# A change to a kernel

A Trainium2 kernel in raw Bass. Each change is traced through the code before it is run; then its result is given, and at the end why.

## The inputs

From the reference program:

~~~python
kernel_name = 'mk_adaln_ffn_d1_seqx_r4_23ee62'
~~~

The reference program's inputs, by name, type and shape:

~~~text
x: float32 [2, 1024, 256]
cond_256: float32 [2, 64]
L0_cond_q_right: float32 [4, 64]
L0_cond_spectral_gate: float32 [1, 1, 1, 64]
L0_ffn_Wr: float32 [8, 256]
L0_ffn_W1: float32 [8, 256, 1024]
L0_ffn_b1: float32 [8, 1024]
L0_ffn_W2: float32 [8, 1024, 256]
L0_ffn_b2: float32 [8, 256]
~~~

## The kernel

This version passes the check below.

~~~python
from contextlib import ExitStack
import numpy as np
import concourse.bass as bass
from concourse import mybir
F32 = mybir.dt.float32
F32R = mybir.dt.float32r
ALU = mybir.AluOpType
ACT = mybir.ActivationFunctionType
AX = mybir.AxisListType
P = 128
EPS = 1e-8
def rotation_terms():
    w, x, y, z = range(4)
    B = [[(w, 1), (x, 1), (y, 1), (z, 1)],
         [(x, -1), (w, 1), (z, -1), (y, 1)],
         [(y, -1), (z, 1), (w, 1), (x, -1)],
         [(z, -1), (y, -1), (x, 1), (w, 1)]]
    J = [[0, -1, -1, -1], [1, 0, -1, 1], [1, 1, 0, -1], [1, -1, 1, 0]]
    component = np.zeros((4, 4, 4), int)
    sign = np.zeros((4, 4, 4), np.float32)
    for o in range(4):
        for c in range(4):
            terms = [B[o][c]] + [(B[k][c][0], J[o][k] * B[k][c][1]) for k in range(4) if k != o]
            for t, (q, s) in enumerate(terms):
                component[o, c, t], sign[o, c, t] = q, s
    return component, sign
def adaln_ffn(nc, x, quat_rows, router_rows, W1, W2, b2, out):
    n_batch, n_seq, C = x.shape
    n_experts, _, F = W1.shape
    E7 = n_experts - 1
    LANES = C // 4
    BLOCK = 512
    N_BLOCKS = n_batch * n_seq // BLOCK
    LAST = N_BLOCKS - 1
    TT = BLOCK // P
    SQ = 32
    QUADS = P // SQ
    KC = C // P
    FT = F // P
    SLOTS = 4
    LAG = 2
    NE = n_experts
    N_QUAT = 4 + 16 + 1
    WARM_UP = 5
    CHUNK = 2 * P
    N_CHUNKS = F // CHUNK
    W2_TILES = 2
    assert C == KC * P == CHUNK and KC == 2 and FT == 2 * N_CHUNKS and N_CHUNKS == 4
    x_blocks = x.rearrange("a (b p j) c -> (a b) p j c", p=P, j=TT)
    x_squares = x.rearrange("a (b t n) (q c) -> (a b) q t n c", t=SQ, n=QUADS * TT, q=QUADS)
    out_blocks = out.rearrange("a (b p j) c -> (a b) p j c", p=P, j=TT)
    with ExitStack() as ctx:
        def sb(name, shape, dt=F32):
            return ctx.enter_context(nc.sbuf_tensor(name, shape, dt))
        def sem(name):
            return ctx.enter_context(nc.semaphore(name))
        ident = sb("ident", [P, P])
        lane_eye = sb("lane_eye", [P, SQ])
        quats = sb("quats", [P, KC * N_QUAT + 16])
        lane_quats = quats[:, 0:KC * N_QUAT].rearrange("p (k n) -> p k n", k=KC)
        left_terms = lane_quats[:, :, 0:4]
        right_terms = lane_quats[:, :, 4:20]
        gate = lane_quats[:, :, 20:21]
        signs = quats[:, KC * N_QUAT:]
        squares = sb("squares", [P, KC, 2 + 1 + 4 + 1])
        norms = sb("norms", [P, 2, KC])
        inv_norms = sb("inv_norms", [P, 2, KC])
        minus_half = sb("minus_half", [P, 2, KC])
        signed = sb("signed", [P, KC, 16])
        terms = sb("terms", [P, KC * 4, 4])
        M = sb("M", [P, KC, 4])
        gated = sb("gated", [P, KC, 4])
        inv_both = sb("inv_both", [P, KC])
        scaled = sb("scaled", [P, KC * 4])
        R = sb("R", [P, KC * 4, SQ])
        small_rows = sb("small_rows", [FT, C + P])
        wr_cols = sb("wr_cols", [P, KC, NE])
        b1_cols = sb("b1_cols", [P, FT])
        w1_raw = sb("w1_raw", [P, KC, F])
        b2_all = sb("b2_all", [P, C])
        w2 = sb("w2", [P, FT, C])
        w1_hi = sb("w1_hi", [P, KC, F], F32R)
        w1_lo = sb("w1_lo", [P, KC, F], F32R)
        wr_hi_lo = sb("wr_hi_lo", [P, KC, QUADS, SQ], F32R)
        w2_parts = sb("w2_parts", [P, FT, 2, C], F32R)
        x_in = sb("x_in", [P, TT, C])
        x_sq = sb("x_sq", [P, QUADS * TT, LANES])
        xT = sb("xT", [P, KC, BLOCK])
        xT_hi = [sb(f"xT_hi{i}", [P, KC, BLOCK], F32R) for i in range(2)]
        xT_lo = [sb(f"xT_lo{i}", [P, KC, BLOCK], F32R) for i in range(2)]
        h_all = sb("h_all", [P, SLOTS, BLOCK])
        h_hi = sb("h_hi", [P, SLOTS, BLOCK], F32R)
        h_lo = sb("h_lo", [P, SLOTS, BLOCK], F32R)
        logits_hi_lo = sb("logits_hi_lo", [P, TT, SQ])
        logits = sb("logits", [P, TT, NE])
        logit_max = sb("logit_max", [P, TT])
        shifted = sb("shifted", [P, TT, NE])
        e_const = sb("e_const", [P, 1])
        exps = sb("exps", [P, TT, NE])
        exp_sum = sb("exp_sum", [P, TT])
        inv_sum = sb("inv_sum", [P, TT])
        prob = sb("prob", [P, TT])
        rest = sb("rest", [P, TT, C])
        part = sb("part", [P, TT, C])
        y = sb("y", [P, TT, C])
        warm = sb("warm", [P, 1])
        acc = [ctx.enter_context(nc.psum_tensor(f"acc{j}", [P, 512], F32)) for j in range(TT)]
        acc_high = [bank[:, 0:C] for bank in acc]
        acc_low = [bank[:, C:2 * C] for bank in acc]
        pre = [ctx.enter_context(nc.psum_tensor(f"pre{i}", [P, 512], F32)) for i in range(2)]
        lT_bank = ctx.enter_context(nc.psum_tensor("lT_bank", [P, 512], F32))
        extra = ctx.enter_context(nc.psum_tensor("extra", [P, 512], F32))
        logitsT = lT_bank[:, :].rearrange("p (j s t) -> p j s t", j=TT, s=QUADS)
        xT_ps = acc[2:]
        wrT_ps = pre[1][:, 0:KC * NE].rearrange("p (k e) -> p k e", k=KC)
        b1_ps = pre[1][:, 32:32 + FT]
        wr_ps = pre[1][:, 64:64 + KC * NE].rearrange("p (k e) -> p k e", k=KC)
        fold_banks = [bank[:, :].rearrange("p (k f) -> p k f", k=KC) for bank in (acc[0], acc[1], lT_bank, extra)]
        q_loaded = sem("q_loaded")
        small_loaded = sem("small_loaded")
        first_x_loaded = [sem(f"first_x_loaded{i}") for i in range(2)]
        w1_loaded = [sem(f"w1_loaded{i}") for i in range(N_CHUNKS)]
        w2_loaded = [sem(f"w2_loaded{i}") for i in range(FT // W2_TILES)]
        b2_loaded = sem("b2_loaded")
        x_loaded = sem("x_loaded")
        x_sq_loaded = sem("x_sq_loaded")
        stored = sem("stored")
        warm_zeroed = sem("warm_zeroed")
        zeroed = sem("zeroed")
        ident_ready = sem("ident_ready")
        consts_ready = sem("consts_ready")
        wr_padded = sem("wr_padded")
        step = sem("step")
        norms_ready = sem("norms_ready")
        inv_norms_ready = sem("inv_norms_ready")
        R_ready = sem("R_ready")
        small_transposed = sem("small_transposed")
        small_copied = sem("small_copied")
        folded = sem("folded")
        wr_folded = sem("wr_folded")
        wr_hi_ready = sem("wr_hi_ready")
        wr_lo_ready = sem("wr_lo_ready")
        w1_hi_ready = sem("w1_hi_ready")
        w1_lo_ready = sem("w1_lo_ready")
        w2_hi_ready = sem("w2_hi_ready")
        w2_lo_ready = sem("w2_lo_ready")
        first_x_turned = sem("first_x_turned")
        x_turned = sem("x_turned")
        xT_hi_ready = sem("xT_hi_ready")
        xT_lo_ready = sem("xT_lo_ready")
        logitsT_done = sem("logitsT_done")
        logits_turned = sem("logits_turned")
        logits_summed = sem("logits_summed")
        max_ready = sem("max_ready")
        shifted_ready = sem("shifted_ready")
        exps_ready = sem("exps_ready")
        sum_ready = sem("sum_ready")
        inv_sum_ready = sem("inv_sum_ready")
        prob_ready = sem("prob_ready")
        rest_ready = sem("rest_ready")
        pre_done = sem("pre_done")
        h_hi_ready = sem("h_hi_ready")
        h_ready = sem("h_ready")
        h_lo_ready = sem("h_lo_ready")
        acc_done = sem("acc_done")
        tile_done = sem("tile_done")
        part_ready = sem("part_ready")
        y_ready = sem("y_ready")
        block = ctx.enter_context(nc.Block())
        def chunk(i):
            return slice(i * CHUNK, (i + 1) * CHUNK)
        def store(engine, j):
            engine.wait_ge(y_ready, TT * LAST + j + 1)
            engine.dma_start(out_blocks[LAST, :, j, :], y[:, j, :]).then_inc(stored, 16)
        @block.sync
        def _(sp):
            sp.dma_start(quats[:, :], quat_rows).then_inc(q_loaded, 16)
            for i in range(2):
                tiles = slice(i * TT // 2, (i + 1) * TT // 2)
                sp.dma_start(x_in[:, tiles, :], x_blocks[0, :, tiles, :]).then_inc(first_x_loaded[i], 16)
            w1_rows = W1[E7].rearrange("(p k) f -> p k f", p=P)
            for i in range(N_CHUNKS):
                sp.dma_start(w1_raw[:, :, chunk(i)], w1_rows[:, :, chunk(i)]).then_inc(w1_loaded[i], 16)
            w2_tiles = W2[E7].rearrange("(t p) c -> p t c", p=P)
            for i in range(FT // W2_TILES):
                tiles = slice(i * W2_TILES, (i + 1) * W2_TILES)
                sp.dma_start(w2[:, tiles, :], w2_tiles[:, tiles, :]).then_inc(w2_loaded[i], 16)
            def load_squares(b):
                for q in range(QUADS):
                    sp.dma_start(x_sq[q * SQ:(q + 1) * SQ, :, :], x_squares[b, q]).then_inc(x_sq_loaded, 16)
            load_squares(1)
            sp.dma_start(b2_all[:, :], b2[E7:E7 + 1, :].to_broadcast([P, C])).then_inc(b2_loaded, 16)
            for b in range(N_BLOCKS):
                if b > 0:
                    sp.wait_ge(y_ready, TT * b)
                    sp.dma_start(out_blocks[b - 1], y[:, :, :]).then_inc(stored, 16)
                if b + 2 < N_BLOCKS:
                    sp.wait_ge(x_turned, KC * (b + 1))
                    load_squares(b + 2)
                if b < LAST:
                    sp.wait_ge(rest_ready, TT * (b + 1))
                    sp.dma_start(x_in[:, :, :], x_blocks[b + 1]).then_inc(x_loaded, 16)
            for j in range(0, TT, 2):
                store(sp, j)
            sp.wait_ge(stored, 16 * (LAST + TT))
        @block.gpsimd
        def _(pool):
            nc.gpsimd.memset(ident[:, :], 0.0).then_inc(zeroed, 1)
            pool.wait_ge(zeroed, 1)
            nc.gpsimd.affine_select(out=ident[:, :], in_=ident[:, :], compare_op=ALU.not_equal, fill=1.0,
                                    base=0, pattern=[[-1, P]], channel_multiplier=1).then_inc(ident_ready, 1)
            nc.gpsimd.memset(minus_half[:, :, :], -0.5).then_inc(consts_ready, 1)
            nc.gpsimd.memset(e_const[:, :], float(np.e)).then_inc(consts_ready, 1)
            nc.gpsimd.memset(wr_hi_lo[:, :, :, :].bitcast(F32), 0.0).then_inc(wr_padded, 1)
            pool.wait_ge(consts_ready, 2)
            pool.wait_ge(norms_ready, 2)
            nc.gpsimd.tensor_tensor(inv_norms[:, :, :], norms[:, :, :], minus_half[:, :, :],
                                    ALU.pow).then_inc(inv_norms_ready, 1)
            for b in range(N_BLOCKS):
                pool.wait_ge(max_ready, b + 1)
                nc.gpsimd.tensor_tensor(shifted[:, :, :], logits[:, :, :],
                                        logit_max[:, :].unsqueeze(2).to_broadcast([P, TT, NE]),
                                        ALU.subtract).then_inc(shifted_ready, 1)
                pool.wait_ge(shifted_ready, b + 1)
                nc.gpsimd.tensor_tensor(exps[:, :, :], e_const[:, :].unsqueeze(2).to_broadcast([P, TT, NE]),
                                        shifted[:, :, :], ALU.pow).then_inc(exps_ready, 1)
        @block.scalar
        def _(act):
            act.dma_start(small_rows[:, :], router_rows).then_inc(small_loaded, 16)
            act.wait_ge(warm_zeroed, 1)
            nc.scalar.activation(warm[:, :], warm[:, :], ACT.Gelu)
            def split_x(b, k):
                if b == 0:
                    act.wait_ge(first_x_turned, k + 1)
                else:
                    act.wait_ge(x_turned, KC * (b - 1) + k + 1)
                nc.scalar.activation(xT_hi[b % 2][:, k, :], xT_ps[k][:, :] if b == 0 else xT[:, k, :],
                                     ACT.Copy).then_inc(xT_hi_ready, 1)
            def split_w1(i):
                act.wait_ge(folded, i + 1)
                nc.scalar.activation(w1_hi[:, :, chunk(i)], fold_banks[i], ACT.Copy).then_inc(w1_hi_ready, 1)
            def split_router():
                act.wait_ge(wr_folded, 1)
                act.wait_ge(wr_padded, 1)
                nc.scalar.activation(wr_hi_lo[:, :, :, 0:NE],
                                     wr_ps.unsqueeze(2).to_broadcast([P, KC, QUADS, NE]),
                                     ACT.Copy).then_inc(wr_hi_ready, 1)
            def gelu(b, f):
                act.wait_ge(pre_done, FT * b + f + 1)
                if f >= SLOTS:
                    act.wait_ge(acc_done, (FT - 1) * b + f + 1 - SLOTS)
                elif b > 0 and f == SLOTS - 1:
                    act.wait_ge(tile_done, TT * b)
                elif b > 0:
                    act.wait_ge(acc_done, (FT - 1) * (b - 1) + FT + f + 1 - SLOTS)
                s = f % SLOTS
                nc.scalar.activation(h_hi[:, s, :], pre[f % 2][:, :], ACT.Gelu,
                                     bias=b1_cols[:, f:f + 1]).then_inc(h_hi_ready, 1)
                nc.scalar.activation(h_all[:, s, :], pre[f % 2][:, :], ACT.Gelu,
                                     bias=b1_cols[:, f:f + 1]).then_inc(h_ready, 1)
            for k in range(KC):
                split_x(0, k)
            split_w1(0)
            split_w1(1)
            split_router()
            act.wait_ge(small_copied, 2)
            for b in range(N_BLOCKS):
                for f in range(FT):
                    gelu(b, f)
                    if b == 0 and f < 2:
                        split_w1(2 + f)
                    if f == 4 and b < LAST:
                        for k in range(KC):
                            split_x(b + 1, k)
            for j in range(1, TT, 2):
                store(act, j)
        @block.vector
        def _(dve):
            nc.vector.memset(warm[:, :], 0.0).then_inc(warm_zeroed, 1)
            nc.vector.memset(squares[:, :, :], EPS).then_inc(step, 1)
            dve.wait_ge(ident_ready, 1)
            nc.vector.tensor_reduce(lane_eye[:, :], ident[:, :].rearrange("p (o l) -> p l o", l=SQ),
                                    AX.X, ALU.add).then_inc(step, 1)
            dve.wait_ge(q_loaded, 16)
            dve.wait_ge(step, 2)
            nc.vector.tensor_tensor(squares[:, :, 0:2], left_terms[:, :, 0:2], left_terms[:, :, 0:2],
                                    ALU.mult).then_inc(step, 1)
            nc.vector.tensor_tensor(squares[:, :, 3:7], right_terms[:, :, ::4], right_terms[:, :, ::4],
                                    ALU.mult).then_inc(step, 1)
            nc.vector.tensor_tensor(signed[:, :, :], right_terms, signs.unsqueeze(1).to_broadcast([P, KC, 16]),
                                    ALU.mult).then_inc(step, 1)
            dve.wait_ge(step, 4)
            nc.vector.tensor_reduce(norms[:, 0, :], squares[:, :, 0:3], AX.X, ALU.add).then_inc(norms_ready, 1)
            nc.vector.tensor_reduce(norms[:, 1, :], squares[:, :, 3:8], AX.X, ALU.add).then_inc(norms_ready, 1)
            dve.wait_ge(step, 5)
            for k in range(KC):
                nc.vector.tensor_tensor(terms[:, 4 * k:4 * k + 4, :],
                                        signed[:, k, :].rearrange("p (c t) -> p c t", t=4),
                                        left_terms[:, k, :].unsqueeze(1).to_broadcast([P, 4, 4]),
                                        ALU.mult).then_inc(step, 1)
            dve.wait_ge(step, 7)
            nc.vector.tensor_reduce(M[:, :, :].rearrange("p k c -> p (k c)"), terms[:, :, :],
                                    AX.X, ALU.add).then_inc(step, 1)
            dve.wait_ge(step, 8)
            nc.vector.tensor_tensor(gated[:, :, :], M[:, :, :], gate.to_broadcast([P, KC, 4]),
                                    ALU.mult).then_inc(step, 1)
            dve.wait_ge(inv_norms_ready, 1)
            nc.vector.tensor_tensor(inv_both[:, :], inv_norms[:, 0, :], inv_norms[:, 1, :],
                                    ALU.mult).then_inc(step, 1)
            dve.wait_ge(step, 10)
            nc.vector.tensor_tensor(scaled[:, :].rearrange("p (k c) -> p k c", k=KC), gated[:, :, :],
                                    inv_both[:, :].unsqueeze(2).to_broadcast([P, KC, 4]),
                                    ALU.mult).then_inc(step, 1)
            dve.wait_ge(step, 11)
            nc.vector.tensor_tensor(R[:, :, :], lane_eye[:, :].unsqueeze(1).to_broadcast([P, KC * 4, SQ]),
                                    scaled[:, :].unsqueeze(2).to_broadcast([P, KC * 4, SQ]),
                                    ALU.mult).then_inc(R_ready, 1)
            dve.wait_ge(small_transposed, 1)
            nc.vector.tensor_copy(wr_cols[:, :, :], wrT_ps).then_inc(small_copied, 1)
            nc.vector.tensor_copy(b1_cols[:, :], b1_ps).then_inc(small_copied, 1)
            def split_x(b, k):
                dve.wait_ge(xT_hi_ready, KC * b + k + 1)
                nc.vector.tensor_tensor(xT_lo[b % 2][:, k, :], xT_ps[k][:, :] if b == 0 else xT[:, k, :],
                                        xT_hi[b % 2][:, k, :].bitcast(F32), ALU.subtract).then_inc(xT_lo_ready, 1)
            def split_w1(i):
                dve.wait_ge(w1_hi_ready, i + 1)
                nc.vector.tensor_tensor(w1_lo[:, :, chunk(i)], fold_banks[i], w1_hi[:, :, chunk(i)].bitcast(F32),
                                        ALU.subtract).then_inc(w1_lo_ready, 1)
            def split_router():
                dve.wait_ge(wr_hi_ready, 1)
                nc.vector.tensor_tensor(wr_hi_lo[:, :, :, NE:2 * NE],
                                        wr_ps.unsqueeze(2).to_broadcast([P, KC, QUADS, NE]),
                                        wr_hi_lo[:, :, :, 0:NE].bitcast(F32), ALU.subtract).then_inc(wr_lo_ready, 1)
            def split_w2(i):
                tiles = slice(i * W2_TILES, (i + 1) * W2_TILES)
                dve.wait_ge(w2_loaded[i], 16)
                nc.vector.tensor_copy(w2_parts[:, tiles, 0, :], w2[:, tiles, :]).then_inc(w2_hi_ready, 1)
                dve.wait_ge(w2_hi_ready, i + 1)
                nc.vector.tensor_tensor(w2_parts[:, tiles, 1, :], w2[:, tiles, :],
                                        w2_parts[:, tiles, 0, :].bitcast(F32), ALU.subtract).then_inc(w2_lo_ready, 1)
            def turn_x(b):
                dve.wait_ge(x_sq_loaded, 16 * QUADS * b)
                for k in range(KC):
                    nc.vector.transpose(xT[:, k, :].rearrange("p (j t s) -> p j s t", j=TT, s=QUADS),
                                        x_sq[:, :, k::KC].rearrange("p (s j) c -> p j s c", j=TT)
                                        ).then_inc(x_turned, 1)
            def low_hidden(b, f):
                s = f % SLOTS
                dve.wait_ge(h_ready, FT * b + f + 1)
                nc.vector.tensor_tensor(h_lo[:, s, :], h_all[:, s, :], h_hi[:, s, :].bitcast(F32),
                                        ALU.subtract).then_inc(h_lo_ready, 1)
            def logits_of(b):
                dve.wait_ge(logitsT_done, b + 1)
                for s in range(QUADS):
                    rows = slice(s * SQ, (s + 1) * SQ)
                    nc.vector.transpose(logits_hi_lo[rows, :, :], logitsT[rows, :, s, :]).then_inc(logits_turned, 1)
                dve.wait_ge(logits_turned, QUADS * (b + 1))
                nc.vector.tensor_reduce(logits[:, :, :],
                                        logits_hi_lo[:, :, 0:2 * NE].rearrange("p j (h e) -> p j e h", h=2),
                                        AX.X, ALU.add).then_inc(logits_summed, 1)
                dve.wait_ge(logits_summed, b + 1)
                nc.vector.tensor_reduce(logit_max[:, :], logits[:, :, :], AX.X, ALU.max).then_inc(max_ready, 1)
            def probability(b):
                dve.wait_ge(exps_ready, b + 1)
                nc.vector.tensor_reduce(exp_sum[:, :], exps[:, :, :], AX.X, ALU.add).then_inc(sum_ready, 1)
                dve.wait_ge(sum_ready, b + 1)
                nc.vector.reciprocal(inv_sum[:, :], exp_sum[:, :]).then_inc(inv_sum_ready, 1)
                dve.wait_ge(inv_sum_ready, b + 1)
                nc.vector.tensor_tensor(prob[:, :], exps[:, :, E7], inv_sum[:, :], ALU.mult).then_inc(prob_ready, 1)
                dve.wait_ge(prob_ready, b + 1)
            def bias_and_x(b, j):
                if b == 0:
                    dve.wait_ge(b2_loaded, 16)
                    dve.wait_ge(first_x_loaded[j * 2 // TT], 16)
                else:
                    dve.wait_ge(x_loaded, 16 * b)
                nc.vector.scalar_tensor_tensor(
                    out=rest[:, j, :], in0=b2_all[:, :], scalar=prob[:, j:j + 1], in1=x_in[:, j, :],
                    op0=ALU.mult, op1=ALU.add).then_inc(rest_ready, 1)
            def finish(b):
                if b > 0:
                    dve.wait_ge(stored, 16 * b)
                dve.wait_ge(rest_ready, TT * (b + 1))
                for j in range(TT):
                    dve.wait_ge(tile_done, TT * b + j + 1)
                    more = rest
                    if b < LAST:
                        nc.vector.scalar_tensor_tensor(
                            out=part[:, j, :], in0=acc_low[j], scalar=prob[:, j:j + 1], in1=rest[:, j, :],
                            op0=ALU.mult, op1=ALU.add).then_inc(part_ready, 1)
                        dve.wait_ge(part_ready, TT * b + j + 1)
                        more = part
                    nc.vector.scalar_tensor_tensor(
                        out=y[:, j, :], in0=acc_high[j], scalar=prob[:, j:j + 1], in1=more[:, j, :],
                        op0=ALU.mult, op1=ALU.add).then_inc(y_ready, 1)
            for k in range(KC):
                split_x(0, k)
            split_w1(0)
            split_w1(1)
            split_router()
            split_w2(0)
            for b in range(N_BLOCKS):
                if b > 0:
                    finish(b - 1)
                low_hidden(b, 0)
                if b == 0:
                    split_w1(2)
                    split_w2(1)
                    low_hidden(b, 1)
                    split_w1(3)
                    logits_of(b)
                else:
                    logits_of(b)
                    low_hidden(b, 1)
                low_hidden(b, 2)
                if b == 0:
                    split_w2(2)
                    low_hidden(b, 3)
                if b < LAST:
                    turn_x(b + 1)
                if b == 0:
                    split_w2(3)
                else:
                    low_hidden(b, 3)
                low_hidden(b, 4)
                if b < LAST:
                    for k in range(KC):
                        split_x(b + 1, k)
                probability(b)
                bias_and_x(b, 0)
                bias_and_x(b, 1)
                low_hidden(b, 5)
                bias_and_x(b, 2)
                bias_and_x(b, 3)
                low_hidden(b, 6)
                low_hidden(b, 7)
            finish(LAST)
        @block.tensor
        def _(pe):
            pe.wait_ge(ident_ready, 1)
            for _ in range(WARM_UP):
                nc.tensor.matmul(lT_bank[:, 0:P], ident[:, :], ident[:, :], start=True, stop=True)
            pe.wait_ge(small_loaded, 16)
            for k in range(KC):
                nc.tensor.transpose(wrT_ps[:, k, :], small_rows[:, k:C:KC], ident[0:NE, 0:NE])
            nc.tensor.transpose(b1_ps, small_rows[:, C:C + P], ident[0:FT, 0:FT]).then_inc(small_transposed, 1)
            channels = x_in[:, :, :].rearrange("p j (m k) -> p j k m", k=KC)
            for i in range(2):
                pe.wait_ge(first_x_loaded[i], 16)
                for k in range(KC):
                    for j in range(i * TT // 2, (i + 1) * TT // 2):
                        last = nc.tensor.transpose(xT_ps[k][:, j * P:(j + 1) * P], channels[:, j, k], ident[:, :])
                    if i == 1:
                        last.then_inc(first_x_turned, 1)
            def fold(i):
                pe.wait_ge(w1_loaded[i], 16)
                for k in range(KC):
                    last = nc.tensor.matmul(fold_banks[i][:, k, :], R[:, 4 * k:4 * k + 4, :], w1_raw[:, k, chunk(i)],
                                            start=True, stop=True)
                last.then_inc(folded, 1)
            def fold_router():
                pe.wait_ge(small_copied, 2)
                for k in range(KC):
                    last = nc.tensor.matmul(wr_ps[:, k, :], R[:, 4 * k:4 * k + 4, :], wr_cols[:, k, :],
                                            start=True, stop=True)
                last.then_inc(wr_folded, 1)
            def router(b):
                if b == 0:
                    pe.wait_ge(wr_lo_ready, 1)
                    pe.wait_ge(w1_lo_ready, 3)
                else:
                    pe.wait_ge(logits_turned, QUADS * b)
                pe.wait_ge(xT_lo_ready, KC * (b + 1))
                for k in range(KC):
                    for part_of_x in (xT_hi, xT_lo):
                        last = nc.tensor.matmul(lT_bank[:, :], wr_hi_lo[:, k, :, :], part_of_x[b % 2][:, k, :],
                                                start=(k == 0 and part_of_x is xT_hi),
                                                stop=(k == KC - 1 and part_of_x is xT_lo))
                last.then_inc(logitsT_done, 1)
            def very_first_product():
                cols = slice(0, P)
                hi, lo = xT_hi[0], xT_lo[0]
                pe.wait_ge(w1_hi_ready, 1)
                for k in range(KC):
                    pe.wait_ge(xT_hi_ready, k + 1)
                    nc.tensor.matmul(pre[0][:, :], w1_hi[:, k, cols], hi[:, k, :], start=(k == 0), stop=False)
                for k in range(KC):
                    pe.wait_ge(xT_lo_ready, k + 1)
                    nc.tensor.matmul(pre[0][:, :], w1_hi[:, k, cols], lo[:, k, :], start=False, stop=False)
                pe.wait_ge(w1_lo_ready, 1)
                for k in range(KC):
                    last = nc.tensor.matmul(pre[0][:, :], w1_lo[:, k, cols], hi[:, k, :],
                                            start=False, stop=(k == KC - 1))
                last.then_inc(pre_done, 1)
            def first_product(b, f):
                if b == 0 and f == 1:
                    pe.wait_ge(wr_lo_ready, 1)
                elif b == 0 and f % 2 == 0:
                    pe.wait_ge(w1_lo_ready, f // 2 + 1)
                if not (b == 0 and f < 2):
                    pe.wait_ge(h_ready, FT * b + f - 1)
                bank = pre[f % 2]
                cols = slice(f * P, (f + 1) * P)
                hi, lo = xT_hi[b % 2], xT_lo[b % 2]
                steps = [(w1_hi, hi, 0), (w1_hi, lo, 0), (w1_hi, hi, 1), (w1_hi, lo, 1), (w1_lo, hi, 0), (w1_lo, hi, 1)]
                for n, (w, part_of_x, k) in enumerate(steps):
                    last = nc.tensor.matmul(bank[:, :], w[:, k, cols], part_of_x[:, k, :],
                                            start=(n == 0), stop=(n == len(steps) - 1))
                last.then_inc(pre_done, 1)
            def high(b, f, j):
                rows = h_hi[:, f % SLOTS, j * P:(j + 1) * P]
                if b < LAST:
                    nc.tensor.matmul(acc[j][:, :], rows, w2_parts[:, f, :, :], start=(f == 0), stop=False)
                else:
                    nc.tensor.matmul(acc_high[j], rows, w2_parts[:, f, 0, :], start=(f == 0), stop=False)
                    nc.tensor.matmul(acc_high[j], rows, w2_parts[:, f, 1, :], start=False, stop=False)
            def low(b, f, j):
                return nc.tensor.matmul(acc_high[j], h_lo[:, f % SLOTS, j * P:(j + 1) * P], w2_parts[:, f, 0, :],
                                        start=False, stop=(f == FT - 1))
            def second_product(b, f):
                if b == 0 and f % W2_TILES == 0:
                    pe.wait_ge(w2_lo_ready, f // W2_TILES + 1)
                pe.wait_ge(h_hi_ready, FT * b + f + 1)
                if f == FT - 1:
                    pe.wait_ge(h_lo_ready, FT * b + f + 1)
                    for j in range(TT):
                        high(b, f, j)
                        low(b, f, j).then_inc(tile_done, 1)
                    return
                for j in range(TT):
                    if f == 0 and b > 0:
                        pe.wait_ge(y_ready, TT * (b - 1) + j + 1)
                    high(b, f, j)
                pe.wait_ge(h_lo_ready, FT * b + f + 1)
                for j in range(TT):
                    last = low(b, f, j)
                last.then_inc(acc_done, 1)
            pe.wait_ge(R_ready, 1)
            fold(0)
            fold_router()
            fold(1)
            for b in range(N_BLOCKS):
                for f in range(FT):
                    if b == 0 and f == 0:
                        very_first_product()
                    else:
                        first_product(b, f)
                    if b == 0 and f < 2:
                        fold(2 + f)
                    if b == 0 and f == LAG:
                        router(0)
                    if b > 0 and f == 0:
                        second_product(b - 1, FT - 1)
                    if f >= LAG:
                        second_product(b, f - LAG)
                second_product(b, FT - 2)
                if b < LAST:
                    router(b + 1)
            second_product(LAST, FT - 1)
def kernel(**inputs):
    import concourse.bacc as _bacc
    from concourse.bass_utils import run_bass_kernel_spmd as _run
    q_right = np.asarray(inputs["L0_cond_q_right"])
    n_quat, lanes = q_right.shape
    n_experts, hidden = inputs["L0_ffn_b1"].shape
    component, sign = rotation_terms()
    by_lane = [np.reshape(a, (-1, lanes // 2, 2)) for a in
               (inputs["cond_256"], q_right, inputs["L0_cond_spectral_gate"])]
    left, right, gate = [a.transpose(1, 2, 0) for a in by_lane]
    quat_rows = np.concatenate([np.concatenate(
        [left[:, :, [0, 1, 1, 1]], right[:, :, component[o].reshape(16)], gate], axis=2) for o in range(n_quat)])
    sign_rows = np.repeat(sign.reshape(n_quat, 16), lanes // 2, axis=0)
    arrays = {
        "x": inputs["x"],
        "quat_rows": np.concatenate([quat_rows.reshape(P, -1), sign_rows], axis=1),
        "router_rows": np.concatenate([inputs["L0_ffn_Wr"],
                                       np.reshape(inputs["L0_ffn_b1"][n_experts - 1], (hidden // P, P))], axis=1),
        "W1": inputs["L0_ffn_W1"],
        "W2": inputs["L0_ffn_W2"],
        "b2": inputs["L0_ffn_b2"],
    }
    arrays = {name: np.ascontiguousarray(a) for name, a in arrays.items()}
    nc = _bacc.Bacc("TRN2", target_bir_lowering=False, num_devices=1)
    args = [nc.dram_tensor(f"in_{name}", a.shape, mybir.dt.from_np(a.dtype), kind="ExternalInput").ap()
            for name, a in arrays.items()]
    out = nc.dram_tensor("out", arrays["x"].shape, F32, kind="ExternalOutput").ap()
    adaln_ffn(nc, *args, out)
    r = _run(nc, [{f"in_{name}": a for name, a in arrays.items()}], core_ids=[0])
    return r.results[0]["out"]
~~~

## The check

Each version is built for the chip and then run in the instruction-level simulator with its race detector on. The run must end, and the outputs must be finite and agree with the reference within bounds. A version can fail by a data race, a semaphore race, a deadlock, NaN or inf, wrong values, a read of memory that it has not written, or a refusal by the build. The simulator fills memory that was never written with NaN and refuses most reads of bytes that still belong to an earlier tile.

## Change 1, to the kernel above

~~~diff
--- before.py
+++ after.py
@@ -41,7 +41,7 @@
     LAG = 2
     NE = n_experts
     N_QUAT = 4 + 16 + 1
-    WARM_UP = 5
+    WARM_UP = 6
     CHUNK = 2 * P
     N_CHUNKS = F // CHUNK
     W2_TILES = 2
@@ -70,8 +70,7 @@
         terms = sb("terms", [P, KC * 4, 4])
         M = sb("M", [P, KC, 4])
         gated = sb("gated", [P, KC, 4])
-        inv_both = sb("inv_both", [P, KC])
-        scaled = sb("scaled", [P, KC * 4])
+        R_raw = sb("R_raw", [P, KC * 4, SQ])
         R = sb("R", [P, KC * 4, SQ])
         small_rows = sb("small_rows", [FT, C + P])
         wr_cols = sb("wr_cols", [P, KC, NE])
@@ -103,7 +102,8 @@
         rest = sb("rest", [P, TT, C])
         part = sb("part", [P, TT, C])
         y = sb("y", [P, TT, C])
-        warm = sb("warm", [P, 1])
+        warm = sb("warm", [P, P])
+        gelu_scratch = sb("gelu_scratch", [P, 1])
         acc = [ctx.enter_context(nc.psum_tensor(f"acc{j}", [P, 512], F32)) for j in range(TT)]
         acc_high = [bank[:, 0:C] for bank in acc]
         acc_low = [bank[:, C:2 * C] for bank in acc]
@@ -112,9 +112,9 @@
         extra = ctx.enter_context(nc.psum_tensor("extra", [P, 512], F32))
         logitsT = lT_bank[:, :].rearrange("p (j s t) -> p j s t", j=TT, s=QUADS)
         xT_ps = acc[2:]
-        wrT_ps = pre[1][:, 0:KC * NE].rearrange("p (k e) -> p k e", k=KC)
-        b1_ps = pre[1][:, 32:32 + FT]
-        wr_ps = pre[1][:, 64:64 + KC * NE].rearrange("p (k e) -> p k e", k=KC)
+        wrT_ps = extra[:, 0:KC * NE].rearrange("p (k e) -> p k e", k=KC)
+        b1_ps = extra[:, 32:32 + FT]
+        wr_ps = extra[:, 64:64 + KC * NE].rearrange("p (k e) -> p k e", k=KC)
         fold_banks = [bank[:, :].rearrange("p (k f) -> p k f", k=KC) for bank in (acc[0], acc[1], lT_bank, extra)]
         q_loaded = sem("q_loaded")
         small_loaded = sem("small_loaded")
@@ -140,6 +140,7 @@
         wr_folded = sem("wr_folded")
         wr_hi_ready = sem("wr_hi_ready")
         wr_lo_ready = sem("wr_lo_ready")
+        w1_first_hi_ready = sem("w1_first_hi_ready")
         w1_hi_ready = sem("w1_hi_ready")
         w1_lo_ready = sem("w1_lo_ready")
         w2_hi_ready = sem("w2_hi_ready")
@@ -174,7 +175,6 @@
             engine.dma_start(out_blocks[LAST, :, j, :], y[:, j, :]).then_inc(stored, 16)
         @block.sync
         def _(sp):
-            sp.dma_start(quats[:, :], quat_rows).then_inc(q_loaded, 16)
             for i in range(2):
                 tiles = slice(i * TT // 2, (i + 1) * TT // 2)
                 sp.dma_start(x_in[:, tiles, :], x_blocks[0, :, tiles, :]).then_inc(first_x_loaded[i], 16)
@@ -226,9 +226,10 @@
                                         shifted[:, :, :], ALU.pow).then_inc(exps_ready, 1)
         @block.scalar
         def _(act):
+            act.dma_start(quats[:, :], quat_rows).then_inc(q_loaded, 16)
             act.dma_start(small_rows[:, :], router_rows).then_inc(small_loaded, 16)
             act.wait_ge(warm_zeroed, 1)
-            nc.scalar.activation(warm[:, :], warm[:, :], ACT.Gelu)
+            nc.scalar.activation(gelu_scratch[:, :], warm[:, 0:1], ACT.Gelu)
             def split_x(b, k):
                 if b == 0:
                     act.wait_ge(first_x_turned, k + 1)
@@ -237,7 +238,7 @@
                 nc.scalar.activation(xT_hi[b % 2][:, k, :], xT_ps[k][:, :] if b == 0 else xT[:, k, :],
                                      ACT.Copy).then_inc(xT_hi_ready, 1)
             def split_w1(i):
-                act.wait_ge(folded, i + 1)
+                act.wait_ge(folded, KC * (i + 1))
                 nc.scalar.activation(w1_hi[:, :, chunk(i)], fold_banks[i], ACT.Copy).then_inc(w1_hi_ready, 1)
             def split_router():
                 act.wait_ge(wr_folded, 1)
@@ -260,9 +261,8 @@
                                      bias=b1_cols[:, f:f + 1]).then_inc(h_ready, 1)
             for k in range(KC):
                 split_x(0, k)
-            split_w1(0)
+            split_router()
             split_w1(1)
-            split_router()
             act.wait_ge(small_copied, 2)
             for b in range(N_BLOCKS):
                 for f in range(FT):
@@ -304,26 +304,31 @@
             dve.wait_ge(step, 8)
             nc.vector.tensor_tensor(gated[:, :, :], M[:, :, :], gate.to_broadcast([P, KC, 4]),
                                     ALU.mult).then_inc(step, 1)
-            dve.wait_ge(inv_norms_ready, 1)
-            nc.vector.tensor_tensor(inv_both[:, :], inv_norms[:, 0, :], inv_norms[:, 1, :],
-                                    ALU.mult).then_inc(step, 1)
-            dve.wait_ge(step, 10)
-            nc.vector.tensor_tensor(scaled[:, :].rearrange("p (k c) -> p k c", k=KC), gated[:, :, :],
-                                    inv_both[:, :].unsqueeze(2).to_broadcast([P, KC, 4]),
-                                    ALU.mult).then_inc(step, 1)
-            dve.wait_ge(step, 11)
-            nc.vector.tensor_tensor(R[:, :, :], lane_eye[:, :].unsqueeze(1).to_broadcast([P, KC * 4, SQ]),
-                                    scaled[:, :].unsqueeze(2).to_broadcast([P, KC * 4, SQ]),
-                                    ALU.mult).then_inc(R_ready, 1)
+            dve.wait_ge(step, 9)
+            nc.vector.tensor_tensor(R_raw[:, :, :], lane_eye[:, :].unsqueeze(1).to_broadcast([P, KC * 4, SQ]),
+                                    gated[:, :, :].rearrange("p k c -> p (k c)").unsqueeze(2)
+                                    .to_broadcast([P, KC * 4, SQ]), ALU.mult).then_inc(step, 1)
             dve.wait_ge(small_transposed, 1)
             nc.vector.tensor_copy(wr_cols[:, :, :], wrT_ps).then_inc(small_copied, 1)
             nc.vector.tensor_copy(b1_cols[:, :], b1_ps).then_inc(small_copied, 1)
+            dve.wait_ge(step, 10)
+            dve.wait_ge(inv_norms_ready, 1)
+            for k in range(KC):
+                mine = slice(4 * k, 4 * k + 4)
+                nc.vector.tensor_scalar(R[:, mine, :], R_raw[:, mine, :], inv_norms[:, 0, k:k + 1],
+                                        inv_norms[:, 1, k:k + 1], ALU.mult, ALU.mult).then_inc(R_ready, 1)
             def split_x(b, k):
                 dve.wait_ge(xT_hi_ready, KC * b + k + 1)
                 nc.vector.tensor_tensor(xT_lo[b % 2][:, k, :], xT_ps[k][:, :] if b == 0 else xT[:, k, :],
                                         xT_hi[b % 2][:, k, :].bitcast(F32), ALU.subtract).then_inc(xT_lo_ready, 1)
+            def first_w1_high(k):
+                dve.wait_ge(folded, k + 1)
+                nc.vector.tensor_copy(w1_hi[:, k, chunk(0)], fold_banks[0][:, k, :]).then_inc(w1_first_hi_ready, 1)
             def split_w1(i):
-                dve.wait_ge(w1_hi_ready, i + 1)
+                if i == 0:
+                    dve.wait_ge(w1_first_hi_ready, KC)
+                else:
+                    dve.wait_ge(w1_hi_ready, i)
                 nc.vector.tensor_tensor(w1_lo[:, :, chunk(i)], fold_banks[i], w1_hi[:, :, chunk(i)].bitcast(F32),
                                         ALU.subtract).then_inc(w1_lo_ready, 1)
             def split_router():
@@ -394,10 +399,12 @@
                         out=y[:, j, :], in0=acc_high[j], scalar=prob[:, j:j + 1], in1=more[:, j, :],
                         op0=ALU.mult, op1=ALU.add).then_inc(y_ready, 1)
             for k in range(KC):
+                first_w1_high(k)
+            for k in range(KC):
                 split_x(0, k)
             split_w1(0)
+            split_router()
             split_w1(1)
-            split_router()
             split_w2(0)
             for b in range(N_BLOCKS):
                 if b > 0:
@@ -437,9 +444,10 @@
             finish(LAST)
         @block.tensor
         def _(pe):
+            pe.wait_ge(warm_zeroed, 1)
+            for _ in range(WARM_UP):
+                nc.tensor.matmul(lT_bank[:, 0:P], warm[:, :], warm[:, :], start=True, stop=True)
             pe.wait_ge(ident_ready, 1)
-            for _ in range(WARM_UP):
-                nc.tensor.matmul(lT_bank[:, 0:P], ident[:, :], ident[:, :], start=True, stop=True)
             pe.wait_ge(small_loaded, 16)
             for k in range(KC):
                 nc.tensor.transpose(wrT_ps[:, k, :], small_rows[:, k:C:KC], ident[0:NE, 0:NE])
@@ -454,10 +462,13 @@
                         last.then_inc(first_x_turned, 1)
             def fold(i):
                 pe.wait_ge(w1_loaded[i], 16)
+                if i == N_CHUNKS - 1:
+                    pe.wait_ge(wr_lo_ready, 1)
                 for k in range(KC):
-                    last = nc.tensor.matmul(fold_banks[i][:, k, :], R[:, 4 * k:4 * k + 4, :], w1_raw[:, k, chunk(i)],
-                                            start=True, stop=True)
-                last.then_inc(folded, 1)
+                    if i == 0:
+                        pe.wait_ge(R_ready, k + 1)
+                    nc.tensor.matmul(fold_banks[i][:, k, :], R[:, 4 * k:4 * k + 4, :], w1_raw[:, k, chunk(i)],
+                                     start=True, stop=True).then_inc(folded, 1)
             def fold_router():
                 pe.wait_ge(small_copied, 2)
                 for k in range(KC):
@@ -477,28 +488,30 @@
                                                 start=(k == 0 and part_of_x is xT_hi),
                                                 stop=(k == KC - 1 and part_of_x is xT_lo))
                 last.then_inc(logitsT_done, 1)
-            def very_first_product():
-                cols = slice(0, P)
+            def opening():
+                tiles = [slice(f * P, (f + 1) * P) for f in range(2)]
                 hi, lo = xT_hi[0], xT_lo[0]
-                pe.wait_ge(w1_hi_ready, 1)
-                for k in range(KC):
-                    pe.wait_ge(xT_hi_ready, k + 1)
-                    nc.tensor.matmul(pre[0][:, :], w1_hi[:, k, cols], hi[:, k, :], start=(k == 0), stop=False)
-                for k in range(KC):
-                    pe.wait_ge(xT_lo_ready, k + 1)
-                    nc.tensor.matmul(pre[0][:, :], w1_hi[:, k, cols], lo[:, k, :], start=False, stop=False)
+                for f in range(2):
+                    for k in range(KC):
+                        if f == 0:
+                            pe.wait_ge(w1_first_hi_ready, k + 1)
+                            pe.wait_ge(xT_hi_ready, k + 1)
+                        nc.tensor.matmul(pre[f][:, :], w1_hi[:, k, tiles[f]], hi[:, k, :], start=(k == 0), stop=False)
+                for f in range(2):
+                    for k in range(KC):
+                        if f == 0:
+                            pe.wait_ge(xT_lo_ready, k + 1)
+                        nc.tensor.matmul(pre[f][:, :], w1_hi[:, k, tiles[f]], lo[:, k, :], start=False, stop=False)
                 pe.wait_ge(w1_lo_ready, 1)
-                for k in range(KC):
-                    last = nc.tensor.matmul(pre[0][:, :], w1_lo[:, k, cols], hi[:, k, :],
-                                            start=False, stop=(k == KC - 1))
-                last.then_inc(pre_done, 1)
+                for f in range(2):
+                    for k in range(KC):
+                        last = nc.tensor.matmul(pre[f][:, :], w1_lo[:, k, tiles[f]], hi[:, k, :],
+                                                start=False, stop=(k == KC - 1))
+                    last.then_inc(pre_done, 1)
             def first_product(b, f):
-                if b == 0 and f == 1:
-                    pe.wait_ge(wr_lo_ready, 1)
-                elif b == 0 and f % 2 == 0:
+                if b == 0 and f % 2 == 0:
                     pe.wait_ge(w1_lo_ready, f // 2 + 1)
-                if not (b == 0 and f < 2):
-                    pe.wait_ge(h_ready, FT * b + f - 1)
+                pe.wait_ge(h_ready, FT * b + f - 1)
                 bank = pre[f % 2]
                 cols = slice(f * P, (f + 1) * P)
                 hi, lo = xT_hi[b % 2], xT_lo[b % 2]
@@ -535,18 +548,16 @@
                 for j in range(TT):
                     last = low(b, f, j)
                 last.then_inc(acc_done, 1)
-            pe.wait_ge(R_ready, 1)
             fold(0)
             fold_router()
             fold(1)
+            opening()
+            fold(2)
+            fold(3)
             for b in range(N_BLOCKS):
                 for f in range(FT):
-                    if b == 0 and f == 0:
-                        very_first_product()
-                    else:
+                    if b > 0 or f > 1:
                         first_product(b, f)
-                    if b == 0 and f < 2:
-                        fold(2 + f)
                     if b == 0 and f == LAG:
                         router(0)
                     if b > 0 and f == 0:
~~~

### Trace

1. The diff, in order.
 - `WARM_UP` becomes 6.
 - `inv_both` and `scaled` go; `R_raw` comes.
 - `warm` becomes [P, P]; `gelu_scratch` is new.
 - `wrT_ps`, `b1_ps` and `wr_ps` move from `pre[1]` to `extra`.
 - `w1_first_hi_ready` is new.
 - The `quats` load moves from SP to ACT.
 - The ACT Gelu warm-up reads `warm[:, 0:1]`; ACT `split_w1` waits `folded` at `KC * (i + 1)`; ACT does the router, then chunk 1.
 - DVE builds `R_raw`, then `R` in two halves, each incrementing `R_ready`.
 - DVE takes the high part of chunk 0 in `first_w1_high`; its later waits shift; router split goes before chunk 1.
 - PE warms on `warm`; `fold` increments per k and has new waits; `opening` replaces the first two products; the folds are reordered.

2. Warm-up. DVE memsets all of `warm` and increments `warm_zeroed`. ACT and PE each wait for 1. ACT writes `gelu_scratch`, so it no longer writes what PE reads. The six matmuls write `lT_bank[:, 0:P]`; the next writer of that bank is `fold(2)` on PE, and matmuls complete in program order. `ident_ready` is still waited before the transposes. This closes.

3. The `step` count: memset 1, `lane_eye` 2, squares 3 and 4, `signed` 5, `terms` 6 and 7, `M` 8, `gated` 9, `R_raw` 10. `R_raw` waits 9, so `gated` and `lane_eye` are complete. `R` waits 10 and `inv_norms_ready` 1. `norms_ready` 2 is raised earlier on DVE, so Pool can supply the inverse. Each pointer scalar `inv_norms[:, i, k:k+1]` is [P, 1] fp32, and both share a dtype. The product is still eye × gated × both inverses. `q_loaded` still reaches 16 from the one moved DMA.

4. Does moving the small results to `extra` leave an unguarded overwrite? PE transposes there; DVE copies after `small_transposed`; `fold_router` waits `small_copied` 2 before writing `wr_ps`. ACT reads it after `wr_folded`, and DVE after `wr_hi_ready`. `fold(3)` waits `wr_lo_ready` 1, which follows both reads. `pre[1]` has no earlier user now, so `opening` can write it freely.

5. `folded` values: fold 0 gives 1 and 2, fold 1 gives 4, fold 2 gives 6, fold 3 gives 8. ACT waits 4, 6 and 8 for chunks 1 to 3. `w1_hi_ready` then reads 1, 2, 3, and DVE waits exactly i. `w1_lo_ready` stays in chunk order 1 to 4. For f = 2, PE waits `w1_lo_ready` 2; f = 4 waits 3; f = 6 waits 4. All agree with the chunks.

6. `opening`. It waits `w1_first_hi_ready` 1 and 2, `xT_hi_ready` 1 and 2, `xT_lo_ready` 1 and 2, then `w1_lo_ready` 1. Two groups are open together, but in separate banks `pre[0]` and `pre[1]`, so one start does not clear the other's bits. Each bank gets hi·hi, hi·lo and lo·hi for both k. `pre_done` rises to 1 after `pre[0]` ends and to 2 after `pre[1]`. ACT reads `pre[0]` at 1 while PE writes `pre[1]`, a different bank. `first_product(0, 2)` waits `h_ready` 1 before rewriting `pre[0]`; f = 3 waits 2; for b = 1, f = 0 it waits 7. This closes.

7. Can the new order stall? DVE copies the small results before finishing `R`; PE produced those before `fold(0)`. DVE then waits `folded` 1 and 2, both from fold 0. ACT's router split needs `wr_folded`, next on PE, and `wr_padded` from Pool before Pool's wait on norms. `fold(3)` needs `wr_lo_ready`, reached on DVE after `split_w1(0)`. ACT's chunk 2 follows `gelu(0, 0)`, which needs only `pre_done` 1. `router(0)` waits `w1_lo_ready` 3, served by DVE after `low_hidden(0, 0)`. No cycle appears.

8. The per-k increments in `fold(0)`. `fold_banks[0]` is `acc[0]`, 512 fp32 columns in one 2 KiB bank. k = 0 writes columns 0–255 and k = 1 writes 256–511, both on all 128 partitions. After k = 0 the count is 1, and DVE leaves `dve.wait_ge(folded, k + 1)` with k = 0 to run `nc.vector.tensor_copy(w1_hi[:, k, chunk(0)], fold_banks[0][:, k, :])`. Does anything hold PE's k = 1 matmul away from that read?

9. PE's only wait between the two matmuls is `R_ready` 2. Both `R_ready` increments come from the `tensor_scalar` pair, which DVE issues before `first_w1_high(0)`. So that wait orders the matmul after `R`, never after the copy. In the other direction DVE waits only `folded` 1, which k = 0 supplies. `w1_first_hi_ready` is waited by PE only in `opening`, after all of fold 0. The two accesses are unordered.

10. The bytes are disjoint, but the Trainium skill's PSUM page says that a TensorE write and a VectorE read in one bank and quadrant at once raise `PSUM_COLLISION`, disjoint columns included, and that the guard must be by bank × quadrant. All four quadrants are shared here. The timing makes overlap likely too: `R_ready` 2 arrives about one short DVE instruction after `R_ready` 1, so the second matmul tends to start as soon as the first ends, just when DVE is released.

11. In the version before, `last.then_inc(folded, 1)` followed both halves, so no reader entered `acc[0]` with a write left. ACT's later reads still wait the full `KC * (i + 1)`; only chunk 0 has the early reader. Its second copy waits `folded` 2 and is clean, as is `split_w1(0)`. `second_product(0, 0)` rewrites `acc[0]` after `w1_lo_ready` 1, also clean. `acc[2]` and `acc[3]` are read before `xT_lo_ready` 2, which PE has waited.

12. Remaining operands: `w1_hi` written as F32R by a DVE copy has a legal dtype size and place. `R_raw` adds 1 KiB per partition and `warm` about 0.5 KiB, small growth. Values and counts otherwise agree.

13. Forecast: the one fault found is the PSUM bank conflict on `acc[0]` between fold 0's k = 1 matmul and `first_w1_high(0)`, unordered on every schedule. The doubt left is whether the detector judges by bank or only by bytes; by bytes alone nothing else would fail.

Verdict before the run: it fails with a data race (chance of passing: 23 in 100).

### Result

The version failed with a data race.

~~~text
PsumBankConflict: PSUM bank conflict (core 0): DVE READ(acc0) and the earlier PE WRITE(acc0) both use PSUM bank 0, partitions 0-31, and nothing orders them: the earlier instruction is PE instruction #19 and engine DVE is only synchronized with PE instructions through #18.
Prior Instruction I-623 :  PE Matmult wait:S[R_ready]>=2 out=[dt.float32@acc0_set+256:[[512, 128], [1, 256]]] in=[dt.float32@w1_raw_set+1024:[[2048, 128], [1, 256]], dt.float32@R_set+128:[[256, 128], [1, 128]]] start_tensor_calc=True stop_tensor_calc=True tile_size=(128, 128) tile_position=(0, 0)  update:S[folded]++1
Current Instruction I-314 : DVE TensorCopy wait:S[folded]>=1 out=[dt.float32r@w1_hi_set:[[2048, 128], [1, 256]]] in=[dt.float32@acc0_set:[[512, 128], [1, 256]]]  update:S[w1_first_hi_ready]++1
~~~

## Trying a fix

Steps 8 to 10 found this: PE instruction #19 is fold 0's k = 1 matmul, writing `acc0_set+256`, and the DVE TensorCopy at `folded` 1 reads `acc0` in bank 0, synchronized only through #18. The first copy must wait for both halves.

~~~diff
--- before.py
+++ after.py
@@ -323,5 +323,5 @@
                                         xT_hi[b % 2][:, k, :].bitcast(F32), ALU.subtract).then_inc(xT_lo_ready, 1)
             def first_w1_high(k):
-                dve.wait_ge(folded, k + 1)
+                dve.wait_ge(folded, KC)
                 nc.vector.tensor_copy(w1_hi[:, k, chunk(0)], fold_banks[0][:, k, :]).then_inc(w1_first_hi_ready, 1)
             def split_w1(i):
~~~

`folded` reaches `KC` only after both matmuls of fold 0, so no PE write to `acc0` remains beside either copy, and the next one waits `w2_lo_ready`. PE needs only the two `R_ready` counts to get there, which DVE raises beforehand, so no cycle forms. Totals and space stay unchanged. The remaining risk is a later fault that the first conflict hid; the counts of `folded`, `w1_hi_ready` and `w1_lo_ready`, and the accesses to `extra`, agree on recount. Chance of passing: 92 in 100.

The patched version passed the check.

The pass confirms that waiting for `KC` on both copies cures the fault and leaves no reported cycle or conflict; the patched version was not run on a chip. It gives up the overlap of the k = 0 copy with the k = 1 matmul. "must wait for both halves" is too strong: k = 1 could have another bank. "PE needs only the two `R_ready` counts" is false: it also waits for loads and `ident_ready`.

## Why change 1 failed

The rule that decides the case is on the Trainium skill's PSUM page: two engines must be ordered per bank and quadrant, even at disjoint columns. Before the change, `last.then_inc(folded, 1)` released the reader after both halves.

A chip is exposed too: if the accesses overlap, that page gives `PSUM_COLLISION`, status 1004 and mostly wrong read data. The chip was not run.

The trace in hindsight. Steps 8 to 10 decided it: the early `folded` 1, the `R_ready` wait that orders only the other way, and the bank × quadrant rule.

The doubt in step 13, "whether the detector judges by bank or only by bytes", is settled: it reports bank 0 for disjoint columns. Step 10's "The timing makes overlap likely too" is an estimate that no run tested. The first run ended at the conflict and so did not test everything closed in steps 2 to 7; the patched version passed with those lines unchanged except the first `folded` wait named in step 7, which agrees with them.

To carry over. When a semaphore increment moves from the last matmul of a PSUM bank to each matmul, check whether the reader it releases can run while a later matmul still writes that bank, even in other columns. A wait on something the reader's engine raised before its read does not order the write after that read.
